# A change to a kernel

A Trainium2 kernel in Tile for eight cores. Each change is traced through the code before it is run; then its result is given, and at the end why.

## The inputs

From the reference program:

~~~python
kernel_name = 'mk_xattn_ffn_d1_seqx_r4_6dcad5'
~~~

The reference program's inputs, by name, type and shape, before any split over the cores:

~~~text
x: bfloat16 [4, 512, 512]
ctx_512: bfloat16 [4, 512, 128]
L0_xattn_W0: bfloat16 [8, 128, 64]
L0_xattn_a_self0: bfloat16 [8, 64]
L0_xattn_a_neigh0: bfloat16 [8, 64]
L0_xattn_b0: bfloat16 [8, 64]
L0_xattn_W1: bfloat16 [8, 512, 64]
L0_xattn_a_self1: bfloat16 [8, 64]
L0_xattn_a_neigh1: bfloat16 [8, 64]
L0_xattn_b1: bfloat16 [8, 64]
L0_ffn_router_w: bfloat16 [32, 512]
L0_ffn_e_bias: bfloat16 [32]
L0_ffn_W_gate: bfloat16 [32, 512, 256]
L0_ffn_W_up: bfloat16 [32, 512, 256]
L0_ffn_W_down: bfloat16 [32, 256, 512]
L0_ffn_shared_gate: bfloat16 [512, 512]
L0_ffn_shared_up: bfloat16 [512, 512]
L0_ffn_shared_down: bfloat16 [512, 512]
~~~

## The kernel

This version passes the check below. Parts that the changes do not touch are left out, as marked.

~~~python
from contextlib import ExitStack
from concourse import mybir
import concourse.bass as bass
from concourse.masks import make_identity
F32 = mybir.dt.float32
BF = mybir.dt.bfloat16
I32 = mybir.dt.int32
U32 = mybir.dt.uint32
AF = mybir.ActivationFunctionType
ALU = mybir.AluOpType
AX = mybir.AxisListType
GROUPS = [list(range(8))]
CORES = ("core_a", "core_b", "hbm")
P = 128
C = 80
NS = 4 * C
OFF = 128.0
LN_1E10 = 23.025850929940457
ABSORB_LIMIT = 0.0
def input_shard_spec():
    return {
        "x": (("core_a", "core_b"), None, None),
        "ctx_512": (("core_a", "core_b"), None, None),
        "L0_ffn_W_gate": (CORES, None, None),
        "L0_ffn_W_up": (CORES, None, None),
        "L0_ffn_W_down": (CORES, None, None),
    }
def kernel(tc, ins, outs):
    nc = tc.nc
    ins = {k: v[tuple(slice(None) for _ in v.shape)] for k, v in ins.items()}
# ... lines 31 to 33 left out
    half = pid % 2
    hall = nc.dram_tensor("h2_all", [2048, 512], BF)[:, :]
# ... lines 36 to 39 left out
    ):
        def ps_a(shape, dt=F32):
            return pp.tile(shape, dt, name="psa", tag="a", bufs=4)
        def ps_b(shape, dt=F32):
            return pp.tile(shape, dt, name="psb", tag="b", bufs=2)
        def ps_c(shape, dt=F32):
            return pp.tile(shape, dt, name="psc", tag="c", bufs=2)
        nc.scalar.preload_act_table_set("natural_log_exp_and_others")
        xg = cp.tile([P, 4, 512], BF, name="xg")
# ... lines 49 to 51 left out
        ctx = cp.tile([P, 4, P], BF, name="ctx")
        nc.sync.dma_start(out=ctx[:], in_=ins["ctx_512"][0].rearrange("(c p) f -> p c f", p=P))
        w0 = cp.tile([P, 8, 64], BF, name="w0")
        nc.sync.dma_start(out=w0[:], in_=ins["L0_xattn_W0"].rearrange("h f o -> f h o"))
        bb = cp.tile([2, 2, 512], BF, name="bb")
        nc.gpsimd.memset(bb[:], 1.0)
        arow = cp.tile([8, 2, P], BF, name="arow")
        for l in range(2):
            nc.sync.dma_start(out=bb[0:1, l, :], in_=ins["L0_xattn_b%d" % l].rearrange("h o -> (h o)").unsqueeze(0))
            for s, n in enumerate(("a_self", "a_neigh")):
                nc.sync.dma_start(out=arow[4 * s:4 * s + 4, l, :],
                                  in_=ins["L0_xattn_%s%d" % (n, l)].rearrange("(c h) o -> c (h o)", h=2))
        w1 = cp.tile([P, 4, 8, 64], BF, name="w1")
        for k in range(4):
            nc.sync.dma_start(out=w1[:, k], in_=ins["L0_xattn_W1"][:, k * P:(k + 1) * P, :].rearrange("h f o -> f h o"))
        xo = cp.tile([P, 2, 512], BF, name="xo")
        nc.sync.dma_start(out=xo[:], in_=x[0, bass.ds(half * 256, 256), :].rearrange("(j p) f -> p j f", p=P))
        rw = cp.tile([32, 512], BF, name="rw")
        nc.sync.dma_start(out=rw[:], in_=ins["L0_ffn_router_w"])
        ebias = cp.tile([P, 32], BF, name="ebias")
        nc.sync.dma_start(out=ebias[:], in_=ins["L0_ffn_e_bias"].partition_broadcast(P))
        raw = {}
        for n in ("gate", "up", "down"):
            raw[n] = cp.tile([P, 4, 512], BF, name="raw_" + n)
            nc.sync.dma_start(out=raw[n][:], in_=ins["L0_ffn_shared_" + n].rearrange("(c p) d -> p c d", p=P))
        wg = cp.tile([P, 4, 4, 256], BF, name="wg")
        wu = cp.tile([P, 4, 4, 256], BF, name="wu")
        wd = cp.tile([P, 4, 2, 512], BF, name="wd")
# ... lines 80 to 83 left out
        ones = cp.tile([P, 512], BF, name="ones")
        cst = cp.tile([P, 3], F32, name="cst")
        ident = cp.tile([P, P], BF, name="ident")
        identf = cp.tile([P, P], F32, name="identf")
        bdm = cp.tile([P, 4, 4, 2, 2], BF, name="bdm")
# ... lines 89 to 92 left out
        make_identity(nc, ident[:])
        nc.gpsimd.tensor_copy(out=identf[:], in_=ident[:])
        x1 = cp.tile([P, 2, 512], F32, name="x1")
        h2 = cp.tile([P, 2, 512], BF, name="h2")
        h2T = cp.tile([P, 4, 256], BF, name="h2T")
        def ln_stats(j):
            st = rp.tile([P, 6], F32, name="st2")
            nc.vector.bn_stats(out=st[:], in_=x1[:, j, :])
            mv2 = rp.tile([P, 2], F32, name="mv2")
            nc.vector.bn_aggr(out=mv2[:], in_=st[:])
            rs2 = rp.tile([P, 1], F32, name="rs2")
            nc.scalar.activation(out=rs2[:], in_=mv2[:, 1:2], func=AF.Ln, bias=cst[:, 0:1])
            nc.scalar.activation(out=rs2[:], in_=rs2[:], func=AF.Exp, scale=-0.5)
            return mv2, rs2
        def ln_apply(j, mv2, rs2):
            nc.vector.tensor_scalar(out=h2[:, j, :], in0=x1[:, j, :], scalar1=mv2[:, 0:1], scalar2=rs2[:],
                                    op0=ALU.subtract, op1=ALU.mult)
        def ln_transpose(j):
            pt = ps_b([P, 4, P], BF)
            for k in range(4):
                nc.tensor.transpose(out=pt[:, k, :], in_=h2[:, j, k * P:(k + 1) * P], identity=ident[:])
            nc.scalar.copy(out=h2T[:, :, j * P:(j + 1) * P], in_=pt[:])
        selall = cp.tile([P, 8, 2, 32], BF, name="selall")
        wtall = cp.tile([P, 8, 2, 32], BF, name="wtall")
        hallv = hall.rearrange("(r j p) f -> p r j f", r=8, j=2)
        gather = ExitStack()
        cc = gather.enter_context(tc.collective(replica_groups=GROUPS, shared_outs=[hall, selall[:], wtall[:]], sems=3))
        s0, s1, s2 = cc.sems
        AT = cp.tile([P, 4, 512], BF, name="AT")
        h = cp.tile([P, 4, 512], BF, name="h")
        xmax = cp.tile([P, 4], F32, name="xmax")
        mv = cp.tile([P, 2, 2], F32, name="mv")
        ssum = cp.tile([P, 2, 2], F32, name="ssum")
        var = cp.tile([P, 2], F32, name="var")
        lnv = cp.tile([P, 4], F32, name="lnv")
        kk = cp.tile([P, 4], F32, name="kk")
        nb = cp.tile([P, 4], F32, name="nb")
        rsum = cp.tile([P, 4], F32, name="rsum")
        rinv = cp.tile([P, 4], F32, name="rinv")
        VA = cp.tile([P, 2, 4], F32, name="VA")
        VH = cp.tile([P, 4], F32, name="VH")
        w0f = w0[:].rearrange("p h o -> p (h o)")
        CA = cp.tile([P, 512], BF, name="CA")
        AhT = cp.tile([P, 4, 256], BF, name="AhT")
        WT0 = cp.tile([P, 4, P], BF, name="WT0")
        WT1 = cp.tile([P, 4, 512], BF, name="WT1")
        aT = cp.tile([P, 2, 2, 4], BF, name="aT")
        BD = cp.tile([P, 2, 4, 8, 2], BF, name="BD")
        nrm = cp.tile([16, 2], F32, name="nrm")
        def junk():
            return rp.tile([P, 512], BF, name="junk")
        def row_max(g):
            gsl = slice(2 * g, 2 * g + 2)
            m1 = rp.tile([P, 2, 256], BF, name="m1")
            nc.vector.tensor_tensor(out=m1[:], in0=xg[:, gsl, 0:256], in1=xg[:, gsl, 256:512], op=ALU.max)
            m2 = rp.tile([P, 2, P], BF, name="m2")
            nc.vector.tensor_tensor(out=m2[:], in0=m1[:, :, 0:128], in1=m1[:, :, 128:256], op=ALU.max)
            nc.vector.tensor_reduce(out=xmax[:, gsl], in_=m2[:], axis=AX.X, op=ALU.max)
        def stats_dve(t):
            st = rp.tile([P, 6], F32, name="st")
            nc.vector.bn_stats(out=st[:], in_=xg[:, t, :])
            nc.vector.bn_aggr(out=mv[:, t, :], in_=st[:])
        def stats_act(t):
            nc.scalar.activation(out=junk()[:], in_=xg[:, t, :], func=AF.Identity, accum_out=ssum[:, 0, t - 2:t - 1])
            nc.scalar.activation(out=junk()[:], in_=xg[:, t, :], func=AF.Square, accum_out=ssum[:, 1, t - 2:t - 1])
        def scale_act(g):
            gsl = slice(2 * g, 2 * g + 2)
            nc.scalar.activation(out=lnv[:, gsl], in_=mv[:, :, 1] if g == 0 else var[:], func=AF.Ln, bias=cst[:, 0:1],
                                 scale=1.0 if g == 0 else 2.0 ** -18)
            nc.scalar.activation(out=kk[:, gsl], in_=lnv[:, gsl], func=AF.Exp, scale=-0.5, bias=cst[:, 1:2])
        def scale_dve(g):
            gsl = slice(2 * g, 2 * g + 2)
            nc.vector.tensor_scalar(out=kk[:, gsl].bitcast(I32), in0=kk[:, gsl].bitcast(I32), scalar1=-256, scalar2=None,
                                    op0=ALU.bitwise_and)
            nc.vector.scalar_tensor_tensor(out=nb[:, gsl], in0=kk[:, gsl], scalar=-1.0, in1=xmax[:, gsl],
                                           op0=ALU.mult, op1=ALU.mult)
        ars = {}
        def exp_row(t):
            ars[t] = rp.tile([P, 512], BF, name="ar")
            nc.scalar.activation(out=ars[t][:], in_=xg[:, t, :], func=AF.Exp, scale=kk[:, t:t + 1], bias=nb[:, t:t + 1],
                                 accum_out=rsum[:, t:t + 1])
        def norm_row(t):
            nc.vector.reciprocal(out=rinv[:, t:t + 1], in_=rsum[:, t:t + 1])
            arn = rp.tile([P, 512], BF, name="arn")
            nc.vector.tensor_scalar(out=arn[:], in0=ars[t][:], scalar1=rinv[:, t:t + 1], scalar2=None, op0=ALU.mult)
            pt = ps_b([P, 4, P], BF)
            for c in range(4):
                nc.tensor.transpose(out=pt[:, c, :], in_=arn[:, c * P:(c + 1) * P], identity=ident[:])
            return pt
        es = {}
        def elu_act(key, z):
            es[key] = rp.tile([P, 512], F32, name="e", bufs=3)
            nc.scalar.activation(out=es[key][:], in_=z[:], func=AF.Exp, bias=cst[:, 2:3])
        def elu_dve(dst, key, z):
            nc.vector.scalar_tensor_tensor(out=dst, in0=z[:], scalar=1.0, in1=es[key][:], op0=ALU.max, op1=ALU.min)
        def ctx_mm(g):
            pca = ps_c([P, 256])
            for c in range(4):
                nc.tensor.matmul(out=pca[:], lhsT=ctx[:, c, :], rhs=AT[:, c, g * 256:(g + 1) * 256], start=(c == 0), stop=(c == 3))
            return pca
        def z0_mm(t):
            nc.tensor.matmul(out=z0[t][:], lhsT=CA[:, t * P:(t + 1) * P], rhs=w0f, start=False, stop=True)
        w1f = w1[:].rearrange("p k h o -> p k (h o)")
        mean = cp.tile([P, 4], F32, name="mean")
        ml = cp.tile([P, 4], F32, name="ml")
        csq = cp.tile([P, 4, P], F32, name="csq")
        va = cp.tile([P, 2], F32, name="va")
        vh = cp.tile([P, 1], F32, name="vh")
        wn = cp.tile([1, 2], F32, name="wn")
        v1 = cp.tile([1, 3], F32, name="v1")
        need = cp.tile([1, 4], F32, name="need")
        okf = cp.tile([1, 1], I32, name="okf")
        pns = {}
        def w_transpose(c):
            pw = ps_c([P, 4, P], BF)
            for k in range(4):
                src = w0f[:, k * P:(k + 1) * P] if c < 0 else w1f[:, k, c * P:(c + 1) * P]
                nc.tensor.transpose(out=pw[:, k, :], in_=src, identity=ident[:])
            return pw
        def w_copy(c, pw, eng):
            dst = WT0[:] if c < 0 else WT1[:, c, :].rearrange("p (k f) -> p k f", k=4)
            (nc.scalar.copy if eng is nc.scalar else nc.vector.tensor_copy)(out=dst, in_=pw[:])
        def wa_norm(l):
            n, WT = (P, WT0) if l == 0 else (512, WT1)
            pw = ps_c([16, n])
            for c in range(4):
                nc.tensor.matmul(out=pw[:], lhsT=BD[:, l, c].rearrange("p h s -> p (h s)"), rhs=WT[:, c, :], start=(c == 0), stop=(c == 3))
            return pw
        def wa_square(l, pw):
            n = P if l == 0 else 512
            nc.scalar.activation(out=junk()[0:16, 0:n], in_=pw[:], func=AF.Square, accum_out=nrm[:, l:l + 1])
        def h_square(c):
            nc.scalar.activation(out=junk()[:], in_=h[:, c, :], func=AF.Square, bias=cst[:, 2:3], accum_out=VH[:, c:c + 1])
        with tc.manual_schedule(engines={mybir.EngineType.PE, mybir.EngineType.Activation, mybir.EngineType.DVE}):
            nc.vector.memset(ones[:], 1.0)
            nc.vector.memset(cst[:, 0:1], 1e-5)
            nc.vector.memset(cst[:, 1:2], LN_1E10)
            nc.vector.memset(cst[:, 2:3], -1.0)
            warm = ps_c([P, 512])
            for i in range(11):
                nc.tensor.matmul(out=warm[:], lhsT=ones[:, 0:P], rhs=ones[:], start=True, stop=True)
            z0 = [ps_a([P, 512]) for _ in range(4)]
            stats_dve(0)
            stats_act(2)
# ... lines 237 to 248 left out
            for l in range(2):
                for s in range(2):
                    nc.gpsimd.tensor_tensor(out=BD[:, l, :, :, s], in0=bdm[:].rearrange("p c d h s -> p c (d h) s")[:, :, :, s],
                                            in1=aT[:, l, s, :].unsqueeze(2).to_broadcast([P, 4, 8]), op=ALU.mult)
            pw = w_transpose(-1)
            exp_row(0)
            sq = rp.tile([P, 2], F32, name="sq")
            nc.vector.tensor_tensor(out=sq[:], in0=ssum[:, 0, :], in1=ssum[:, 0, :], op=ALU.mult)
            nc.vector.scalar_tensor_tensor(out=var[:], in0=ssum[:, 1, :], scalar=512.0, in1=sq[:], op0=ALU.mult, op1=ALU.subtract)
            w_copy(-1, pw, nc.vector)
            nc.vector.tensor_scalar(out=var[:], in0=var[:], scalar1=0.0, scalar2=None, op0=ALU.max)
            pw = w_transpose(0)
            exp_row(1)
            scale_act(1)
            pt0 = norm_row(0)
            w_copy(0, pw, nc.vector)
            pt1 = norm_row(1)
# ... lines 266 to 268 left out
            nc.vector.tensor_copy(out=AT[:, :, 0:P], in_=pt0[:])
            pw = w_transpose(1)
            nc.vector.tensor_copy(out=AT[:, :, P:2 * P], in_=pt1[:])
            w_copy(1, pw, nc.scalar)
            pca = ctx_mm(0)
            nc.gpsimd.tensor_copy(out=mean[:, 0:2], in_=mv[:, :, 0])
            nc.gpsimd.tensor_scalar(out=mean[:, 2:4], in0=ssum[:, 0, :], scalar1=1.0 / 512, scalar2=None, op0=ALU.mult)
            nc.gpsimd.tensor_tensor(out=ml[:], in0=xmax[:], in1=mean[:], op=ALU.subtract)
            nc.gpsimd.tensor_tensor(out=ml[:], in0=ml[:], in1=kk[:], op=ALU.mult)
            nc.gpsimd.tensor_scalar(out=ml[:], in0=ml[:], scalar1=-1e10, scalar2=None, op0=ALU.add)
            nc.gpsimd.tensor_tensor(out=VA[:, 0, :], in0=ml[:], in1=ml[:], op=ALU.mult)
            nc.gpsimd.tensor_scalar(out=VA[:, 0, :], in0=VA[:, 0, :], scalar1=-1.0, scalar2=None, op0=ALU.mult)
            nc.gpsimd.tensor_tensor(out=csq[:], in0=ctx[:], in1=ctx[:], op=ALU.mult)
            for w in (64, 32, 16):
                nc.gpsimd.tensor_tensor(out=csq[:, :, 0:w], in0=csq[:, :, 0:w], in1=csq[:, :, w:2 * w], op=ALU.add)
            pt2 = norm_row(2)
            nc.vector.tensor_copy(out=CA[:, 0:256], in_=pca[:])
            z0_mm(0)
            z0_mm(1)
            nc.scalar.copy(out=AT[:, :, 2 * P:3 * P], in_=pt2[:])
            pt3 = norm_row(3)
            nc.vector.tensor_copy(out=AT[:, :, 3 * P:4 * P], in_=pt3[:])
            elu_act(0, z0[0])
            elu_act(1, z0[1])
            pca = ctx_mm(1)
            nc.vector.tensor_copy(out=CA[:, 256:512], in_=pca[:])
            z0_mm(2)
            z0_mm(3)
            elu_dve(h[:, 0, :], 0, z0[0])
            pw = w_transpose(2)
            w_copy(2, pw, nc.scalar)
            elu_act(2, z0[2])
            elu_dve(h[:, 1, :], 1, z0[1])
            elu_act(3, z0[3])
            z1 = [ps_a([P, 512]) for _ in range(2)]
            for j in range(2):
                nc.tensor.matmul(out=z1[j][:], lhsT=ones[0:2, 0:P], rhs=bb[:, 1, :], start=True, stop=False)
            h_square(0)
            elu_dve(h[:, 2, :], 2, z0[2])
            elu_dve(h[:, 3, :], 3, z0[3])
            pq = [ps_b([P, 2, 256]) for _ in range(2)]
            for c in range(4):
                for q in range(4):
                    nc.tensor.matmul(out=pq[q // 2][:, q % 2, :], lhsT=h[:, c, q * P:(q + 1) * P], rhs=AT[:, c, bass.ds(half * 256, 256)],
                                     start=(c == 0 and q % 2 == 0), stop=(c == 3), skip_group_check=True)
            h_square(1)
            nc.vector.tensor_scalar(out=AhT[:, 0:2, :], in0=pq[0][:], scalar1=-1.0, scalar2=None, op0=ALU.add)
            nc.scalar.activation(out=AhT[:, 2:4, :], in_=pq[1][:], func=AF.Identity, bias=cst[:, 2:3])
            h_square(2)
            pw = w_transpose(3)
            w_copy(3, pw, nc.vector)
            nc.vector.tensor_reduce(out=VA[:, 1, :], in_=csq[:, :, 0:16], axis=AX.X, op=ALU.add)
            nc.vector.tensor_reduce(out=va[:], in_=VA[:], axis=AX.X, op=ALU.max)
            for j in range(2):
                for q in range(4):
                    nc.tensor.matmul(out=z1[j][:], lhsT=AhT[:, q, j * P:(j + 1) * P], rhs=w1f[:, q, :],
                                     start=False, stop=(q == 3))
            ys = [rp.tile([P, 512], F32, name="y") for _ in range(2)]
            elu_act("a", z1[0])
            elu_act("b", z1[1])
            pw0 = wa_norm(0)
            pw1 = wa_norm(1)
            wa_square(0, pw0)
            h_square(3)
            pv = ps_c([1, 2, P])
            for i in range(2):
                nc.tensor.transpose(out=pv[:, i, :], in_=va[:, i:i + 1], identity=identf[:])
            nc.vector.tensor_reduce(out=v1[:, 0:2], in_=pv[:], axis=AX.X, op=ALU.max)
            elu_dve(ys[0][:], "a", z1[0])
            nc.vector.scalar_tensor_tensor(out=x1[:, 0, :], in0=ys[0][:], scalar=-1.0, in1=xo[:, 0, :], op0=ALU.add, op1=ALU.add)
            wa_square(1, pw1)
            s0_ = ln_stats(0)
            nc.vector.tensor_reduce(out=vh[:], in_=VH[:], axis=AX.X, op=ALU.max)
            elu_dve(ys[1][:], "b", z1[1])
            pv = ps_c([1, P])
            nc.tensor.transpose(out=pv[:], in_=vh[:], identity=identf[:])
            pn = ps_c([1, 2, 16])
            for l in range(2):
                nc.tensor.transpose(out=pn[:, l, :], in_=nrm[:, l:l + 1], identity=identf[0:16, 0:16])
            nc.vector.scalar_tensor_tensor(out=x1[:, 1, :], in0=ys[1][:], scalar=-1.0, in1=xo[:, 1, :], op0=ALU.add, op1=ALU.add)
            nc.vector.tensor_reduce(out=v1[:, 2:3], in_=pv[:], axis=AX.X, op=ALU.max)
            nc.vector.tensor_reduce(out=wn[:], in_=pn[:], axis=AX.X, op=ALU.max)
            ln_apply(0, *s0_)
            ln_transpose(0)
            nc.vector.scalar_tensor_tensor(out=need[:, 0:2], in0=wn[:], scalar=4.0 * 1.1 * 2.0 ** 52, in1=v1[:, 1:3], op0=ALU.mult, op1=ALU.mult)
            s1_ = ln_stats(1)
            nc.vector.tensor_tensor(out=need[:, 2:3], in0=need[:, 0:1], in1=need[:, 1:2], op=ALU.max)
            nc.vector.tensor_scalar(out=need[:, 3:4], in0=need[:, 2:3], scalar1=2.0 ** 40, scalar2=v1[:, 0:1], op0=ALU.max, op1=ALU.add)
            nc.vector.tensor_scalar(out=okf[:], in0=need[:, 3:4], scalar1=ABSORB_LIMIT, scalar2=None, op0=ALU.is_le)
            ln_apply(1, *s1_)
            ln_transpose(1)
            rwT = cp.tile([P, 4, 32], BF, name="rwT")
            pt = ps_c([P, 4, 32], BF)
            for k in range(4):
                nc.tensor.transpose(out=pt[:, k, :], in_=rw[:, k * P:(k + 1) * P], identity=ident[0:32, 0:32])
            nc.scalar.copy(out=rwT[:], in_=pt[:])
        Z = cp.tile([P, 31, P], BF, name="Z")
        nc.gpsimd.memset(Z[:, 0:15, :], 0.0)
        nc.gpsimd.memset(Z[:, 15:31, :], 1.0)
        nc.gpsimd.affine_select(out=Z[:, 15, :], in_=Z[:, 15, :], compare_op=ALU.is_gt, fill=0.0, base=0,
                                pattern=[[1, P]], channel_multiplier=-1)
        nc.gpsimd.affine_select(out=Z[:, 15, :], in_=Z[:, 15, :], compare_op=ALU.not_equal, fill=-OFF, base=0,
                                pattern=[[1, P]], channel_multiplier=-1)
        iota_d = cp.tile([P, C, 16], BF, name="iota_d")
        nc.gpsimd.iota(iota_d[:], pattern=[[1, C], [0, 16]], base=-int(OFF), channel_multiplier=0,
                       allow_small_or_imprecise_dtypes=True)
        slotpos = cp.tile([P, 3], F32, name="slotpos")
        nc.gpsimd.iota(slotpos[:], pattern=[[P, 3]], base=-int(OFF), channel_multiplier=1, allow_small_or_imprecise_dtypes=True)
        emask = cp.tile([P, 3, 4], F32, name="emask")
# ... lines 378 to 383 left out
        ecnt = cp.tile([P, 3, 4], F32, name="ecnt")
# ... lines 385 to 388 left out
        esel = cp.tile([32, 32, C], BF, name="esel")
        nc.gpsimd.memset(esel[:], 1.0)
        nc.gpsimd.affine_select(out=esel[:], in_=esel[:], compare_op=ALU.is_equal, fill=0.0, base=0,
                                pattern=[[-1, 32], [0, C]], channel_multiplier=1)
        tokw = cp.tile([P, 16, 6], BF, name="tokw")
        nc.gpsimd.iota(tokw[:, :, 0], pattern=[[P, 16]], base=0, channel_multiplier=0, allow_small_or_imprecise_dtypes=True)
        nc.gpsimd.iota(tokw[:, :, 1], pattern=[[0, 16]], base=0, channel_multiplier=1, allow_small_or_imprecise_dtypes=True)
        act = cp.tile([P, 6, 2, P], BF, name="act")
        nc.gpsimd.memset(act[:], 0.0)
        sc = cp.tile([P, 2, 36], F32, name="sc")
        gs = cp.tile([P, 2, 13], F32, name="gs")
        gt = cp.tile([P, 2, 8], F32, name="gt")
        mk = cp.tile([P, 2, 36], F32, name="mk")
        mt = cp.tile([P, 2, 8], F32, name="mt")
# ... lines 403 to 405 left out
        with tc.If(ok < 1):
            with tc.sbuf_pool(name="dense", bufs=1) as fp:
                feat = fp.tile([P, 4, 512], BF, name="feat")
                hd = fp.tile([P, 4, 512], BF, name="hd")
                vT = fp.tile([P, 4, 512], BF, name="vT")
                tb = fp.tile([P, 512], F32, name="tb")
                wab = fp.tile([P, 5, 8, 2], BF, name="wab")
                wcol = fp.tile([P, 4, 2], BF, name="wcol")
                M = fp.tile([P, 4, 512], F32, name="M")
                mvd = fp.tile([P, 4, 2], F32, name="mvd")
                mh = fp.tile([P, 4], F32, name="mh")
                nc.vector.memset(mh[:], -0.5)
                for t in range(4):
                    st = fp.tile([P, 6], F32, name="std")
                    nc.vector.bn_stats(out=st[:], in_=xg[:, t, :])
                    nc.vector.bn_aggr(out=mvd[:, t, :], in_=st[:])
                rsd = fp.tile([P, 4], F32, name="rsd")
# ... lines 423 to 436 left out
                def dense(layer, kt, wts, dst):
                    w_first = 0 if layer == 0 else 1
                    with tc.For_i(0, 4, 1) as t:
                        pf = ps_a([P, 512])
                        for k in range(kt):
                            nc.tensor.matmul(out=pf[:], lhsT=vT[:, k, bass.ds(t * P, P)], rhs=wts[k], start=(k == 0), stop=(k == kt - 1))
                        nc.vector.tensor_copy(out=feat[:, bass.ds(t, 1), :], in_=pf[:].unsqueeze(1))
                    with tc.For_i(0, 8, 1) as hh:
                        nc.vector.tensor_copy(out=wcol[:, 0:kt, :], in_=wab[:, w_first:w_first + kt, bass.ds(hh, 1), :].rearrange("p k h s -> p k (h s)"))
                        pb = ps_a([P, 512])
                        for k in range(kt):
                            nc.tensor.matmul(out=pb[:], lhsT=wcol[:, k, 1:2].to_broadcast([P, P]), rhs=vT[:, k, :],
                                             start=(k == 0), stop=(k == kt - 1))
                        nc.scalar.copy(out=tb[:], in_=pb[:])
                        with tc.For_i(0, 4, 1) as t:
                            pz = ps_b([P, 1])
                            for k in range(kt):
                                nc.tensor.matmul(out=pz[:], lhsT=vT[:, k, bass.ds(t * P, P)], rhs=wcol[:, k, 0:1], start=(k == 0), stop=(k == kt - 1))
                            sv = fp.tile([P, 1], F32, name="sv")
                            nc.vector.tensor_copy(out=sv[:], in_=pz[:])
                            s_ = fp.tile([P, 512], F32, name="s_")
                            nc.vector.tensor_scalar(out=s_[:], in0=tb[:], scalar1=sv[:], scalar2=None, op0=ALU.add)
                            nc.vector.scalar_tensor_tensor(out=s_[:], in0=s_[:], scalar=0.2, in1=s_[:], op0=ALU.mult, op1=ALU.max)
                            nc.vector.tensor_tensor(out=s_[:], in0=s_[:], in1=M[:, bass.ds(t, 1), :].rearrange("p o n -> p (o n)"), op=ALU.add)
                            nm = fp.tile([P, 1], F32, name="nm")
                            nc.vector.tensor_reduce(out=nm[:], in_=s_[:], axis=AX.X, op=ALU.max, negate=True)
                            pe = fp.tile([P, 512], BF, name="pe")
                            sm = fp.tile([P, 1], F32, name="sm")
                            nc.scalar.activation(out=pe[:], in_=s_[:], func=AF.Exp, bias=nm[:], accum_out=sm[:])
                            nc.vector.reciprocal(out=sm[:], in_=sm[:])
                            nc.vector.tensor_scalar(out=pe[:], in0=pe[:], scalar1=sm[:], scalar2=None, op0=ALU.mult)
                            ptt = ps_c([P, 4, P], BF)
                            for c in range(4):
                                nc.tensor.transpose(out=ptt[:, c, :], in_=pe[:, c * P:(c + 1) * P], identity=ident[:])
                            pT = fp.tile([P, 4, P], BF, name="pT")
                            nc.vector.tensor_copy(out=pT[:], in_=ptt[:])
                            po = ps_a([P, 64])
                            nc.tensor.matmul(out=po[:], lhsT=ones[0:1, 0:P], rhs=bb[0:1, layer, bass.ds(hh * 64, 64)], start=True, stop=False)
                            for c in range(4):
                                nc.tensor.matmul(out=po[:], lhsT=pT[:, c, :], rhs=feat[:, c, bass.ds(hh * 64, 64)], start=False, stop=(c == 3))
                            ed = fp.tile([P, 64], F32, name="ed")
                            nc.scalar.activation(out=ed[:], in_=po[:], func=AF.Exp)
                            nc.vector.tensor_scalar(out=ed[:], in0=ed[:], scalar1=1.0, scalar2=-1.0, op0=ALU.min, op1=ALU.add)
                            nc.vector.tensor_tensor(out=dst[:, bass.ds(t, 1), bass.ds(hh * 64, 64)], in0=po[:].unsqueeze(1), in1=ed[:].unsqueeze(1), op=ALU.max)
# ... lines 481 to 483 left out
                nc.vector.tensor_copy(out=vT[:, 0, :], in_=ptt[:].rearrange("p c n -> p (c n)"))
                dense(0, 1, [w0[:].rearrange("p h o -> p (h o)")], hd)
                for k in range(4):
                    ptt = ps_c([P, 4, P], BF)
                    for c in range(4):
                        nc.tensor.transpose(out=ptt[:, c, :], in_=hd[:, c, k * P:(k + 1) * P], identity=ident[:])
                    nc.vector.tensor_copy(out=vT[:, k, :], in_=ptt[:].rearrange("p c n -> p (c n)"))
                yd = fp.tile([P, 4, 512], F32, name="yd")
                dense(1, 4, [w1[:, k].rearrange("p h o -> p (h o)") for k in range(4)], yd)
                nc.vector.tensor_tensor(out=x1[:], in0=yd[:, bass.ds(half * 2, 2), :], in1=xo[:], op=ALU.add)
                for j in range(2):
                    ln_apply(j, *ln_stats(j))
                    ln_transpose(j)
        stack = ExitStack()
        wp = stack.enter_context(tc.sbuf_pool(name="work", bufs=1))
        sel = wp.tile([P, 2, 32], BF, name="sel")
        wt = wp.tile([P, 2, 32], BF, name="wt")
        if True:
            i0 = 0
            for j in range(2):
                i0 += cc.remote_dma_broadcast_einops(hallv[:, :, j, :], h2[:, j, :], remote_sem=s0, repeat="R p f -> S p R f")
            lg = ps_b([P, 2, 32])
            for j in range(2):
                for k in range(4):
                    nc.tensor.matmul(out=lg[:, j, :], lhsT=h2T[:, k, j * P:(j + 1) * P], rhs=rwT[:, k, :],
                                     start=(k == 0), stop=(k == 3))
            scores = wp.tile([P, 2, 32], F32, name="scores")
# ... lines 511 to 514 left out
            pm = wp.tile([P, 2, 16], F32, name="pm")
            pa = wp.tile([P, 2, 16], F32, name="pa")
# ... lines 517 to 521 left out
            g1 = wp.tile([P, 2, 8], F32, name="g1")
            g2 = wp.tile([P, 2, 8], F32, name="g2")
# ... lines 524 to 526 left out
            gv = wp.tile([P, 2, 8], F32, name="gv")
            gr = wp.tile([P, 2, 13], F32, name="gr")
# ... lines 529 to 533 left out
            gm = wp.tile([P, 2, 8], F32, name="gm")
# ... lines 535 to 538 left out
            mvv = wp.tile([P, 2, 8], F32, name="mvv")
            mr = wp.tile([P, 2, 36], F32, name="mr")
# ... lines 541 to 543 left out
            for j in range(2):
                nc.vector.match_replace(out=mr[:, j, :], in_to_replace=mt[:, j, :], in_values=mk[:, j, :], imm_value=-2e30)
            nc.vector.tensor_scalar(out=sel[:], in0=mr[:, :, 0:32], scalar1=-2e30, scalar2=None, op0=ALU.is_equal)
            i1 = cc.remote_dma_broadcast_einops(selall[:], sel[:], remote_sem=s1, repeat="R p j e -> S p R j e")
            ws = wp.tile([P, 2, 32], F32, name="ws")
            nc.vector.tensor_tensor(out=ws[:], in0=scores[:], in1=sel[:], op=ALU.mult)
            wsum = wp.tile([P, 2], F32, name="wsum")
            nc.vector.tensor_reduce(out=wsum[:], in_=ws[:], axis=AX.X, op=ALU.add)
            nc.vector.tensor_scalar(out=wsum[:], in0=wsum[:], scalar1=1e-20, scalar2=None, op0=ALU.add)
            nc.vector.reciprocal(out=wsum[:], in_=wsum[:])
# ... lines 554 to 558 left out
            for n in ("gate", "up", "down"):
                shT[n] = wp.tile([P, 4, 512], BF, name="shT_" + n)
# ... lines 561 to 565 left out
            sact = wp.tile([P, 4, 256], BF, name="sact")
            for c in range(4):
# ... lines 568 to 572 left out
                th = rp.tile([P, 256], F32, name="th")
                nc.scalar.activation(out=th[:], in_=pg[:, 0, :], func=AF.Tanh, scale=0.5)
                nc.vector.scalar_tensor_tensor(out=th[:], in0=th[:], scalar=1.0, in1=pg[:, 0, :], op0=ALU.add, op1=ALU.mult)
                nc.vector.scalar_tensor_tensor(out=sact[:, c, :], in0=th[:], scalar=0.5, in1=pg[:, 1, :], op0=ALU.mult, op1=ALU.mult)
            cc.wait_inc(s1, i1, acquire=[selall[:]])
            cc.wait_inc(s2, i2, acquire=[wtall[:]])
            cc.wait_inc(s0, i0, acquire=[hall])
            gather.close()
        selv = selall[:].rearrange("p r j e -> p (r j) e")
# ... lines 582 to 586 left out
        posm = wp.tile([P, 4, 16], BF, name="posm")
        nc.vector.tensor_copy(out=posm[:].rearrange("p e a -> p a e"), in_=ppos[:])
        nc.scalar.copy(out=tokw[:, :, 2:6], in_=wtall[:].rearrange("p r j e -> p (r j) e")[:, :, bass.ds(pid * 4, 4)])
        D = wp.tile([P, 4, C, 16], BF, name="D", tag="d")
# ... lines 591 to 594 left out
        slot_f = wp.tile([P, 3, 6], F32, name="slot_f")
        tok = wp.tile([P, 3], I32, name="tok")
        Xg = wp.tile([P, 3, 512], BF, name="Xg")
# ... lines 598 to 606 left out
        slotw = wp.tile([P, 3], F32, name="slotw")
        for k in range(3):
            n = rows[k]
            wm = rp.tile([P, 4], F32, name="wm")
# ... lines 611 to 616 left out
        posT = wp.tile([32, 256], BF, name="posT")
        nc.vector.tensor_copy(out=posT[:], in_=ppt[:])
        eselv = esel[:].rearrange("e f c -> e (f c)")
        ST = wp.tile([P, 3, 8, 256], BF, name="ST")
# ... lines 621 to 628 left out
        XgT = wp.tile([P, 4, NS], BF, name="XgT")
# ... lines 630 to 635 left out
        Y = wp.tile([P, 3, 512], BF, name="Y")
        Yall = [wp.tile([rows[k], 8, 512], BF, name="Yall%d" % k) for k in range(3)]
        chunks = [[(0, 0, 80, 0), (1, 0, 48, 80)], [(1, 48, 32, 0), (2, 0, 80, 32), (3, 0, 16, 112)], [(3, 16, 64, 0)]]
        with tc.collective(replica_groups=GROUPS, shared_outs=[t_[:] for t_ in Yall], sems=3) as cc:
# ... lines 640 to 643 left out
            def hidden(e):
# ... lines 645 to 650 left out
                th = rp.tile([P, 2, C], F32, name="the")
# ... lines 652 to 658 left out
            incs = []
            def finish_tile(k):
                n = rows[k]
                py = ps_a([P, 512])
                steps = [(ch[0], c) for ch in chunks[k] for c in range(2)]
                for i, (e, c) in enumerate(steps):
                    nc.tensor.matmul(out=py[0:n, :], lhsT=act[:, index[(k, e)], c, 0:n], rhs=wd[:, e, c, :],
                                     start=(i == 0), stop=(i == len(steps) - 1))
                nc.scalar.activation(out=Y[0:n, k, :], in_=py[0:n, :], func=AF.Copy, scale=slotw[0:n, k:k + 1])
                incs.append(cc.remote_dma_broadcast_einops(Yall[k][:], Y[0:n, k, :], remote_sem=cc.sems[k], repeat="R p f -> S p R f"))
# ... lines 669 to 675 left out
            for k in range(3):
                cc.wait_inc(cc.sems[k], incs[k], acquire=[Yall[k][:]])
        fin = wp.tile([P, 2, 512], BF, name="fin")
        finall = [wp.tile([P, 8, 512], BF, name="finall%d" % j, tag="df"[j]) for j in range(2)]
        with tc.collective(replica_groups=GROUPS, shared_outs=[t_[:] for t_ in finall], sems=2) as cc:
# ... lines 681 to 694 left out
            for j in range(2):
                cc.wait_inc(cc.sems[j], incs[j], acquire=[finall[j][:]])
        ov = out.flatten().rearrange("(r j p f) -> p r j f", r=8, j=2, p=P)
        for j in range(2):
# ... lines 699 to 702 left out
~~~

## The check

Each version is built for the chip and then run in the instruction-level simulator with its race detector on. The run must end, and the outputs must be finite and agree with the reference within bounds. A version can fail by a data race, a semaphore race, a deadlock, NaN or inf, wrong values, a read of memory that it has not written, or a refusal by the build. The simulator fills memory that was never written with NaN and refuses most reads of bytes that still belong to an earlier tile. Tile gives a tile its slot at its first write; tiles of one tag take their slots in the order in which the code first writes them, while other ready work may be reordered; a deadlock over slots is found when the kernel is built. The race detector takes semaphore waits and drains, with what follows from them, as order. Queue order serves between TensorE's matmuls and transposes, except in the row-tile case below; on another engine it does not order a compute instruction's write after an earlier compute instruction's read, whatever the distance. It also counts as data races, when nothing orders them, two engines on one PSUM bank and 32-partition quadrant, reads included; two matmuls from different row tiles of one tiling mode into one bank and quadrant; and two Pool instructions in which different Q7 cores both read or both write the same 16 partitions, the cores being counted from each operand's start partition. A wait on an engine's compute instruction covers its earlier compute instructions. Most reads of SBUF or PSUM bytes last written under another tensor's name are refused, padding included.

## Change 1, to the kernel above

~~~diff
--- before.py
+++ after.py
@@ -17,6 +17,7 @@
 OFF = 128.0
 LN_1E10 = 23.025850929940457
 ABSORB_LIMIT = 0.0
+ORDERED = {mybir.EngineType.PE, mybir.EngineType.Activation, mybir.EngineType.DVE}
 def input_shard_spec():
     return {
         "x": (("core_a", "core_b"), None, None),
@@ -61,9 +62,9 @@
             for s, n in enumerate(("a_self", "a_neigh")):
                 nc.sync.dma_start(out=arow[4 * s:4 * s + 4, l, :],
                                   in_=ins["L0_xattn_%s%d" % (n, l)].rearrange("(c h) o -> c (h o)", h=2))
-        w1 = cp.tile([P, 4, 8, 64], BF, name="w1")
-        for k in range(4):
-            nc.sync.dma_start(out=w1[:, k], in_=ins["L0_xattn_W1"][:, k * P:(k + 1) * P, :].rearrange("h f o -> f h o"))
+        w1r = cp.tile([P, 8, 4, 64], BF, name="w1r")
+        nc.sync.dma_start(out=w1r[:], in_=ins["L0_xattn_W1"].rearrange("h (p k) o -> p h k o", k=4))
+        w1 = [w1r[:, :, k, :] for k in range(4)]
         xo = cp.tile([P, 2, 512], BF, name="xo")
         nc.sync.dma_start(out=xo[:], in_=x[0, bass.ds(half * 256, 256), :].rearrange("(j p) f -> p j f", p=P))
         rw = cp.tile([32, 512], BF, name="rw")
@@ -95,26 +96,34 @@
         x1 = cp.tile([P, 2, 512], F32, name="x1")
         h2 = cp.tile([P, 2, 512], BF, name="h2")
         h2T = cp.tile([P, 4, 256], BF, name="h2T")
-        def ln_stats(j):
+        def ln_stats_dve(j):
             st = rp.tile([P, 6], F32, name="st2")
             nc.vector.bn_stats(out=st[:], in_=x1[:, j, :])
             mv2 = rp.tile([P, 2], F32, name="mv2")
             nc.vector.bn_aggr(out=mv2[:], in_=st[:])
-            rs2 = rp.tile([P, 1], F32, name="rs2")
-            nc.scalar.activation(out=rs2[:], in_=mv2[:, 1:2], func=AF.Ln, bias=cst[:, 0:1])
-            nc.scalar.activation(out=rs2[:], in_=rs2[:], func=AF.Exp, scale=-0.5)
-            return mv2, rs2
-        def ln_apply(j, mv2, rs2):
-            nc.vector.tensor_scalar(out=h2[:, j, :], in0=x1[:, j, :], scalar1=mv2[:, 0:1], scalar2=rs2[:],
+            return mv2, rp.tile([P, 2], F32, name="rs2")
+        def ln_stats_act(s_):
+            mv2, rs2 = s_
+            nc.scalar.activation(out=rs2[:, 0:1], in_=mv2[:, 1:2], func=AF.Ln, bias=cst[:, 0:1])
+            nc.scalar.activation(out=rs2[:, 0:1], in_=rs2[:, 0:1], func=AF.Exp, scale=-0.5)
+        def ln_bias(s_):
+            mv2, rs2 = s_
+            nc.vector.scalar_tensor_tensor(out=rs2[:, 1:2], in0=mv2[:, 0:1], scalar=-1.0, in1=rs2[:, 0:1], op0=ALU.mult, op1=ALU.mult)
+        def ln_apply_act(j, s_):
+            mv2, rs2 = s_
+            nc.scalar.activation(out=h2[:, j, :], in_=x1[:, j, :], func=AF.Identity, scale=rs2[:, 0:1], bias=rs2[:, 1:2])
+        def ln_apply(j, s_):
+            mv2, rs2 = s_
+            nc.vector.tensor_scalar(out=h2[:, j, :], in0=x1[:, j, :], scalar1=mv2[:, 0:1], scalar2=rs2[:, 0:1],
                                     op0=ALU.subtract, op1=ALU.mult)
-        def ln_transpose(j):
+        def ln_transpose(j, eng):
             pt = ps_b([P, 4, P], BF)
             for k in range(4):
                 nc.tensor.transpose(out=pt[:, k, :], in_=h2[:, j, k * P:(k + 1) * P], identity=ident[:])
-            nc.scalar.copy(out=h2T[:, :, j * P:(j + 1) * P], in_=pt[:])
+            (nc.scalar.copy if eng is nc.scalar else nc.vector.tensor_copy)(out=h2T[:, :, j * P:(j + 1) * P], in_=pt[:])
         selall = cp.tile([P, 8, 2, 32], BF, name="selall")
         wtall = cp.tile([P, 8, 2, 32], BF, name="wtall")
-        hallv = hall.rearrange("(r j p) f -> p r j f", r=8, j=2)
+        hallv = [hall[j * 1024:(j + 1) * 1024, :].rearrange("(r p) f -> p r f", r=8) for j in range(2)]
         gather = ExitStack()
         cc = gather.enter_context(tc.collective(replica_groups=GROUPS, shared_outs=[hall, selall[:], wtall[:]], sems=3))
         s0, s1, s2 = cc.sems
@@ -192,7 +201,6 @@
             return pca
         def z0_mm(t):
             nc.tensor.matmul(out=z0[t][:], lhsT=CA[:, t * P:(t + 1) * P], rhs=w0f, start=False, stop=True)
-        w1f = w1[:].rearrange("p k h o -> p k (h o)")
         mean = cp.tile([P, 4], F32, name="mean")
         ml = cp.tile([P, 4], F32, name="ml")
         csq = cp.tile([P, 4, P], F32, name="csq")
@@ -206,7 +214,7 @@
         def w_transpose(c):
             pw = ps_c([P, 4, P], BF)
             for k in range(4):
-                src = w0f[:, k * P:(k + 1) * P] if c < 0 else w1f[:, k, c * P:(c + 1) * P]
+                src = w0f[:, k * P:(k + 1) * P] if c < 0 else w1[k][:, 2 * c:2 * c + 2, :]
                 nc.tensor.transpose(out=pw[:, k, :], in_=src, identity=ident[:])
             return pw
         def w_copy(c, pw, eng):
@@ -223,14 +231,16 @@
             nc.scalar.activation(out=junk()[0:16, 0:n], in_=pw[:], func=AF.Square, accum_out=nrm[:, l:l + 1])
         def h_square(c):
             nc.scalar.activation(out=junk()[:], in_=h[:, c, :], func=AF.Square, bias=cst[:, 2:3], accum_out=VH[:, c:c + 1])
-        with tc.manual_schedule(engines={mybir.EngineType.PE, mybir.EngineType.Activation, mybir.EngineType.DVE}):
+        filler = ps_c([P, 512])
+        def warm(n, cols=512):
+            for i in range(n):
+                nc.tensor.matmul(out=filler[:, 0:cols], lhsT=ones[:, 0:P], rhs=ones[:, 0:cols], start=True, stop=True)
+        with tc.manual_schedule(engines=ORDERED):
             nc.vector.memset(ones[:], 1.0)
             nc.vector.memset(cst[:, 0:1], 1e-5)
             nc.vector.memset(cst[:, 1:2], LN_1E10)
             nc.vector.memset(cst[:, 2:3], -1.0)
-            warm = ps_c([P, 512])
-            for i in range(11):
-                nc.tensor.matmul(out=warm[:], lhsT=ones[:, 0:P], rhs=ones[:], start=True, stop=True)
+            warm(11)
             z0 = [ps_a([P, 512]) for _ in range(4)]
             stats_dve(0)
             stats_act(2)
@@ -251,26 +261,51 @@
                     nc.gpsimd.tensor_tensor(out=BD[:, l, :, :, s], in0=bdm[:].rearrange("p c d h s -> p c (d h) s")[:, :, :, s],
                                             in1=aT[:, l, s, :].unsqueeze(2).to_broadcast([P, 4, 8]), op=ALU.mult)
             pw = w_transpose(-1)
+            warm(3)
             exp_row(0)
             sq = rp.tile([P, 2], F32, name="sq")
             nc.vector.tensor_tensor(out=sq[:], in0=ssum[:, 0, :], in1=ssum[:, 0, :], op=ALU.mult)
             nc.vector.scalar_tensor_tensor(out=var[:], in0=ssum[:, 1, :], scalar=512.0, in1=sq[:], op0=ALU.mult, op1=ALU.subtract)
             w_copy(-1, pw, nc.vector)
             nc.vector.tensor_scalar(out=var[:], in0=var[:], scalar1=0.0, scalar2=None, op0=ALU.max)
-            pw = w_transpose(0)
+            scale_act(1)
             exp_row(1)
-            scale_act(1)
             pt0 = norm_row(0)
-            w_copy(0, pw, nc.vector)
-            pt1 = norm_row(1)
             scale_dve(1)
             exp_row(2)
             exp_row(3)
+            pw = w_transpose(0)
             nc.vector.tensor_copy(out=AT[:, :, 0:P], in_=pt0[:])
+            pt1 = norm_row(1)
+            warm(2)
+            nc.vector.tensor_copy(out=AT[:, :, P:2 * P], in_=pt1[:])
+            w_copy(0, pw, nc.scalar)
+            pca = ctx_mm(0)
+            pt2 = norm_row(2)
+            warm(1)
+            nc.vector.tensor_copy(out=CA[:, 0:256], in_=pca[:])
+            nc.scalar.copy(out=AT[:, :, 2 * P:3 * P], in_=pt2[:])
+            z0_mm(0)
+            pt3 = norm_row(3)
+            z0_mm(1)
+            nc.vector.tensor_copy(out=AT[:, :, 3 * P:4 * P], in_=pt3[:])
+            elu_act(0, z0[0])
+            elu_act(1, z0[1])
             pw = w_transpose(1)
-            nc.vector.tensor_copy(out=AT[:, :, P:2 * P], in_=pt1[:])
+            pca = ctx_mm(1)
+            nc.vector.tensor_copy(out=CA[:, 256:512], in_=pca[:])
             w_copy(1, pw, nc.scalar)
-            pca = ctx_mm(0)
+            warm(1)
+            z0_mm(2)
+            z0_mm(3)
+            elu_dve(h[:, 0, :], 0, z0[0])
+            elu_act(2, z0[2])
+            elu_dve(h[:, 1, :], 1, z0[1])
+            elu_act(3, z0[3])
+            z1 = [ps_a([P, 512]) for _ in range(2)]
+            for j in range(2):
+                nc.tensor.matmul(out=z1[j][:], lhsT=ones[0:2, 0:P], rhs=bb[:, 1, :], start=True, stop=False)
+            h_square(0)
             nc.gpsimd.tensor_copy(out=mean[:, 0:2], in_=mv[:, :, 0])
             nc.gpsimd.tensor_scalar(out=mean[:, 2:4], in0=ssum[:, 0, :], scalar1=1.0 / 512, scalar2=None, op0=ALU.mult)
             nc.gpsimd.tensor_tensor(out=ml[:], in0=xmax[:], in1=mean[:], op=ALU.subtract)
@@ -281,87 +316,71 @@
             nc.gpsimd.tensor_tensor(out=csq[:], in0=ctx[:], in1=ctx[:], op=ALU.mult)
             for w in (64, 32, 16):
                 nc.gpsimd.tensor_tensor(out=csq[:, :, 0:w], in0=csq[:, :, 0:w], in1=csq[:, :, w:2 * w], op=ALU.add)
-            pt2 = norm_row(2)
-            nc.vector.tensor_copy(out=CA[:, 0:256], in_=pca[:])
-            z0_mm(0)
-            z0_mm(1)
-            nc.scalar.copy(out=AT[:, :, 2 * P:3 * P], in_=pt2[:])
-            pt3 = norm_row(3)
-            nc.vector.tensor_copy(out=AT[:, :, 3 * P:4 * P], in_=pt3[:])
-            elu_act(0, z0[0])
-            elu_act(1, z0[1])
-            pca = ctx_mm(1)
-            nc.vector.tensor_copy(out=CA[:, 256:512], in_=pca[:])
-            z0_mm(2)
-            z0_mm(3)
-            elu_dve(h[:, 0, :], 0, z0[0])
-            pw = w_transpose(2)
-            w_copy(2, pw, nc.scalar)
-            elu_act(2, z0[2])
-            elu_dve(h[:, 1, :], 1, z0[1])
-            elu_act(3, z0[3])
-            z1 = [ps_a([P, 512]) for _ in range(2)]
-            for j in range(2):
-                nc.tensor.matmul(out=z1[j][:], lhsT=ones[0:2, 0:P], rhs=bb[:, 1, :], start=True, stop=False)
-            h_square(0)
             elu_dve(h[:, 2, :], 2, z0[2])
             elu_dve(h[:, 3, :], 3, z0[3])
             pq = [ps_b([P, 2, 256]) for _ in range(2)]
             for c in range(4):
                 for q in range(4):
-                    nc.tensor.matmul(out=pq[q // 2][:, q % 2, :], lhsT=h[:, c, q * P:(q + 1) * P], rhs=AT[:, c, bass.ds(half * 256, 256)],
+                    nc.tensor.matmul(out=pq[q // 2][:, q % 2, :], lhsT=h[:, c, q::4], rhs=AT[:, c, bass.ds(half * 256, 256)],
                                      start=(c == 0 and q % 2 == 0), stop=(c == 3), skip_group_check=True)
+                if c == 1:
+                    pw = w_transpose(2)
+            nc.vector.tensor_reduce(out=VA[:, 1, :], in_=csq[:, :, 0:16], axis=AX.X, op=ALU.add)
+            nc.vector.tensor_reduce(out=va[:], in_=VA[:], axis=AX.X, op=ALU.max)
             h_square(1)
             nc.vector.tensor_scalar(out=AhT[:, 0:2, :], in0=pq[0][:], scalar1=-1.0, scalar2=None, op0=ALU.add)
             nc.scalar.activation(out=AhT[:, 2:4, :], in_=pq[1][:], func=AF.Identity, bias=cst[:, 2:3])
-            h_square(2)
+            w_copy(2, pw, nc.scalar)
             pw = w_transpose(3)
             w_copy(3, pw, nc.vector)
-            nc.vector.tensor_reduce(out=VA[:, 1, :], in_=csq[:, :, 0:16], axis=AX.X, op=ALU.add)
-            nc.vector.tensor_reduce(out=va[:], in_=VA[:], axis=AX.X, op=ALU.max)
+            warm(1)
             for j in range(2):
                 for q in range(4):
-                    nc.tensor.matmul(out=z1[j][:], lhsT=AhT[:, q, j * P:(j + 1) * P], rhs=w1f[:, q, :],
+                    nc.tensor.matmul(out=z1[j][:], lhsT=AhT[:, q, j * P:(j + 1) * P], rhs=w1[q],
                                      start=False, stop=(q == 3))
+            pv = ps_c([1, 2, P])
+            for i in range(2):
+                nc.tensor.transpose(out=pv[:, i, :], in_=va[:, i:i + 1], identity=identf[:])
             ys = [rp.tile([P, 512], F32, name="y") for _ in range(2)]
             elu_act("a", z1[0])
             elu_act("b", z1[1])
+            elu_dve(ys[0][:], "a", z1[0])
             pw0 = wa_norm(0)
+            nc.vector.scalar_tensor_tensor(out=x1[:, 0, :], in0=ys[0][:], scalar=-1.0, in1=xo[:, 0, :], op0=ALU.add, op1=ALU.add)
+            wa_square(0, pw0)
+            h_square(2)
+            s0_ = ln_stats_dve(0)
+            nc.vector.tensor_reduce(out=v1[:, 0:2], in_=pv[:], axis=AX.X, op=ALU.max)
             pw1 = wa_norm(1)
-            wa_square(0, pw0)
+            elu_dve(ys[1][:], "b", z1[1])
             h_square(3)
-            pv = ps_c([1, 2, P])
-            for i in range(2):
-                nc.tensor.transpose(out=pv[:, i, :], in_=va[:, i:i + 1], identity=identf[:])
-            nc.vector.tensor_reduce(out=v1[:, 0:2], in_=pv[:], axis=AX.X, op=ALU.max)
-            elu_dve(ys[0][:], "a", z1[0])
-            nc.vector.scalar_tensor_tensor(out=x1[:, 0, :], in0=ys[0][:], scalar=-1.0, in1=xo[:, 0, :], op0=ALU.add, op1=ALU.add)
+            ln_stats_act(s0_)
+            ln_bias(s0_)
+            nc.vector.scalar_tensor_tensor(out=x1[:, 1, :], in0=ys[1][:], scalar=-1.0, in1=xo[:, 1, :], op0=ALU.add, op1=ALU.add)
             wa_square(1, pw1)
-            s0_ = ln_stats(0)
+            ln_apply_act(0, s0_)
             nc.vector.tensor_reduce(out=vh[:], in_=VH[:], axis=AX.X, op=ALU.max)
-            elu_dve(ys[1][:], "b", z1[1])
+            s1_ = ln_stats_dve(1)
+            ln_transpose(0, nc.vector)
             pv = ps_c([1, P])
             nc.tensor.transpose(out=pv[:], in_=vh[:], identity=identf[:])
             pn = ps_c([1, 2, 16])
             for l in range(2):
                 nc.tensor.transpose(out=pn[:, l, :], in_=nrm[:, l:l + 1], identity=identf[0:16, 0:16])
-            nc.vector.scalar_tensor_tensor(out=x1[:, 1, :], in0=ys[1][:], scalar=-1.0, in1=xo[:, 1, :], op0=ALU.add, op1=ALU.add)
+            ln_stats_act(s1_)
             nc.vector.tensor_reduce(out=v1[:, 2:3], in_=pv[:], axis=AX.X, op=ALU.max)
             nc.vector.tensor_reduce(out=wn[:], in_=pn[:], axis=AX.X, op=ALU.max)
-            ln_apply(0, *s0_)
-            ln_transpose(0)
-            nc.vector.scalar_tensor_tensor(out=need[:, 0:2], in0=wn[:], scalar=4.0 * 1.1 * 2.0 ** 52, in1=v1[:, 1:3], op0=ALU.mult, op1=ALU.mult)
-            s1_ = ln_stats(1)
-            nc.vector.tensor_tensor(out=need[:, 2:3], in0=need[:, 0:1], in1=need[:, 1:2], op=ALU.max)
-            nc.vector.tensor_scalar(out=need[:, 3:4], in0=need[:, 2:3], scalar1=2.0 ** 40, scalar2=v1[:, 0:1], op0=ALU.max, op1=ALU.add)
-            nc.vector.tensor_scalar(out=okf[:], in0=need[:, 3:4], scalar1=ABSORB_LIMIT, scalar2=None, op0=ALU.is_le)
-            ln_apply(1, *s1_)
-            ln_transpose(1)
+            ln_apply(1, s1_)
             rwT = cp.tile([P, 4, 32], BF, name="rwT")
             pt = ps_c([P, 4, 32], BF)
             for k in range(4):
                 nc.tensor.transpose(out=pt[:, k, :], in_=rw[:, k * P:(k + 1) * P], identity=ident[0:32, 0:32])
             nc.scalar.copy(out=rwT[:], in_=pt[:])
+            nc.vector.scalar_tensor_tensor(out=need[:, 0:2], in0=wn[:], scalar=4.0 * 1.1 * 2.0 ** 52, in1=v1[:, 1:3], op0=ALU.mult, op1=ALU.mult)
+            nc.vector.tensor_tensor(out=need[:, 2:3], in0=need[:, 0:1], in1=need[:, 1:2], op=ALU.max)
+            nc.vector.tensor_scalar(out=need[:, 3:4], in0=need[:, 2:3], scalar1=2.0 ** 40, scalar2=v1[:, 0:1], op0=ALU.max, op1=ALU.add)
+            nc.vector.tensor_scalar(out=okf[:], in0=need[:, 3:4], scalar1=ABSORB_LIMIT, scalar2=None, op0=ALU.is_le)
+            ln_transpose(1, nc.scalar)
         Z = cp.tile([P, 31, P], BF, name="Z")
         nc.gpsimd.memset(Z[:, 0:15, :], 0.0)
         nc.gpsimd.memset(Z[:, 15:31, :], 1.0)
@@ -391,7 +410,7 @@
         nc.gpsimd.affine_select(out=esel[:], in_=esel[:], compare_op=ALU.is_equal, fill=0.0, base=0,
                                 pattern=[[-1, 32], [0, C]], channel_multiplier=1)
         tokw = cp.tile([P, 16, 6], BF, name="tokw")
-        nc.gpsimd.iota(tokw[:, :, 0], pattern=[[P, 16]], base=0, channel_multiplier=0, allow_small_or_imprecise_dtypes=True)
+        nc.gpsimd.iota(tokw[:, :, 0].rearrange("p (r j) -> p r j", j=2), pattern=[[P, 8], [1024, 2]], base=0, channel_multiplier=0, allow_small_or_imprecise_dtypes=True)
         nc.gpsimd.iota(tokw[:, :, 1], pattern=[[0, 16]], base=0, channel_multiplier=1, allow_small_or_imprecise_dtypes=True)
         act = cp.tile([P, 6, 2, P], BF, name="act")
         nc.gpsimd.memset(act[:], 0.0)
@@ -486,22 +505,22 @@
                 for k in range(4):
                     ptt = ps_c([P, 4, P], BF)
                     for c in range(4):
-                        nc.tensor.transpose(out=ptt[:, c, :], in_=hd[:, c, k * P:(k + 1) * P], identity=ident[:])
+                        nc.tensor.transpose(out=ptt[:, c, :], in_=hd[:, c, k::4], identity=ident[:])
                     nc.vector.tensor_copy(out=vT[:, k, :], in_=ptt[:].rearrange("p c n -> p (c n)"))
                 yd = fp.tile([P, 4, 512], F32, name="yd")
-                dense(1, 4, [w1[:, k].rearrange("p h o -> p (h o)") for k in range(4)], yd)
+                dense(1, 4, w1, yd)
                 nc.vector.tensor_tensor(out=x1[:], in0=yd[:, bass.ds(half * 2, 2), :], in1=xo[:], op=ALU.add)
                 for j in range(2):
-                    ln_apply(j, *ln_stats(j))
-                    ln_transpose(j)
+                    s_ = ln_stats_dve(j)
+                    ln_stats_act(s_)
+                    ln_apply(j, s_)
+                    ln_transpose(j, nc.scalar)
         stack = ExitStack()
         wp = stack.enter_context(tc.sbuf_pool(name="work", bufs=1))
         sel = wp.tile([P, 2, 32], BF, name="sel")
         wt = wp.tile([P, 2, 32], BF, name="wt")
         if True:
-            i0 = 0
-            for j in range(2):
-                i0 += cc.remote_dma_broadcast_einops(hallv[:, :, j, :], h2[:, j, :], remote_sem=s0, repeat="R p f -> S p R f")
+            i0 = cc.remote_dma_broadcast_einops(hallv[0], h2[:, 0, :], remote_sem=s0, repeat="R p f -> S p R f")
             lg = ps_b([P, 2, 32])
             for j in range(2):
                 for k in range(4):
@@ -545,6 +564,7 @@
                 nc.vector.match_replace(out=mr[:, j, :], in_to_replace=mt[:, j, :], in_values=mk[:, j, :], imm_value=-2e30)
             nc.vector.tensor_scalar(out=sel[:], in0=mr[:, :, 0:32], scalar1=-2e30, scalar2=None, op0=ALU.is_equal)
             i1 = cc.remote_dma_broadcast_einops(selall[:], sel[:], remote_sem=s1, repeat="R p j e -> S p R j e")
+            i0 += cc.remote_dma_broadcast_einops(hallv[1], h2[:, 1, :], remote_sem=s0, repeat="R p f -> S p R f")
             ws = wp.tile([P, 2, 32], F32, name="ws")
             nc.vector.tensor_tensor(out=ws[:], in0=scores[:], in1=sel[:], op=ALU.mult)
             wsum = wp.tile([P, 2], F32, name="wsum")
~~~

### Trace

1. Hunks, in order.
- `ORDERED` names three engines.
- `w1` [P,4,8,64] becomes `w1r` [P,8,4,64], loaded by one DMA, plus a list of four strided views.
- The LN helpers are split; `rs2` becomes [P,2]; the apply may run on Activation.
- `hallv` becomes two row halves of `hall`.
- `w1f` goes; `w_transpose` takes [P,2,64] views.
- `filler` (tag "c", 2 slots) replaces the local `warm` tile and is written at six places.
- The softmax, z0, z1 and LN sequence is reordered; `h` is read with `q::4`.
- The iota of `tokw` column 0 changes; the dense path uses `k::4`; the second half of the `hall` broadcast moves after `i1`.

2. `w1r`. The source view `"h (p k) o -> p h k o", k=4` gives p step 256, h step 32768, k step 64, o step 1. Dims k and o merge into 256 contiguous elements, so three dims remain. The destination has partitions outermost and is contiguous. Partition p of `w1[k]` holds feature 4p+k. Size is 4096 bytes per partition, as before.

3. Does the left operand use the same feature order? `lhsT=h[:, c, q::4]` has 512/4 = 128 columns, so output partition p is feature 4p+q. At q=0 the columns are 0,4,..,508; at q=3 they are 3,7,..,511. The result goes to `AhT[:, q]` through `pq[q // 2][:, q % 2, :]`, and `z1` multiplies `AhT[:, q, ...]` by `rhs=w1[q]`. Every feature is summed once. The output column order (h o) is 8*64 = 512, matching `bb`.

4. `WT1` now has permuted columns: column k*128+p is feature 4p+k. Chunk c takes heads 2c and 2c+1, which are rows (h o) c*128 to c*128+127, as `BD[:, 1, c]` expects. `wa_square` sums squares over all 512 columns, and a permutation leaves that sum alone. In dense, `hd[:, c, k::4]` gives `vT[:, k]` features 4p+k, matching `w1`. The making of `wab` and any other use of `w1` there is hidden.

5. Are the strided operands legal? `w1[q]` is [P,8,64] with steps 256 and 1; partitions come from dim 0, and the moving size is 512, one bank. `w1[k][:, 2c:2c+2, :]` has 128 elements. Stationary step 4 is inside the range the Trainium skill states for fast weight load. Element counts agree with `z1[j][:]` [P,512] and `pw[:, k, :]` [P,128]. Whether the builder compares ranks as well as counts is not shown.

6. `filler` holds one of two "c" slots from `warm(11)` until the `warm(1)` before the z1 products. Does any "c" tile then wait for itself? One slot, S, remains.
- `w_transpose(-1)` takes S; DVE's `w_copy(-1)` frees it without needing later PE work.
- `w_transpose(0)` takes S; Activation's `w_copy(0)` frees it, after `exp_row(2)` and `exp_row(3)`.
- `ctx_mm(0)` takes S; the `CA[:, 0:256]` copy frees it.
- `w_transpose(1)` takes S, and `ctx_mm(1)` is written before `w_copy(1, pw, nc.scalar)`. PE must wait there for Activation. Ahead of `w_copy(1)` Activation has `AT[:, :, 2P:3P]`, `elu_act(0)` and `elu_act(1)`; these need `pt2`, `z0_mm(0)` and `z0_mm(1)`, all ahead of `ctx_mm(1)` on PE. No cycle.
- `w_transpose(2)` at c==1 needs the second `CA` copy: done by DVE before `h`.
- `w_transpose(3)` needs Activation's `w_copy(2)`, which follows the `AhT[:, 2:4]` activation and so needs all pq products, earlier on PE. It closes too.
The uses of tag "c" in the hidden lines before `w_transpose(-1)` cannot be traced.

7. Tail of tag "c". `pv` and `pw0` take two slots. `pw1` needs one freed by `wa_square(0)` or the `v1[:, 0:2]` reduce, both before it in the code and neither waiting on it. The second `pv` takes the other; `pn` waits for `wa_square(1)`, which reads `pw1` and does not wait for `pn`. `rwT`'s `pt` waits for the `v1[:, 2:3]` or `wn` reduce. Free.

8. `ars` with `exp_row(3)` ahead of `norm_row(1)`. If `rp` has two buffers, row 3 takes row 1's slot and Activation waits for DVE's `arn` in `norm_row(1)`. Ahead of that, DVE does `scale_dve(1)` and the `AT[:, :, 0:P]` copy, which need `scale_act(1)` and `pt0`, not `exp_row(3)`. With one buffer, row 2 waits on the same instruction. The value is safe: the slot passes on only after its reader.

9. `scale_act(1)` before `exp_row(1)`: `var` is finished by the DVE `max` just above. It writes `kk[:, 2:4]`; `exp_row(1)` reads `kk[:, 1:2]`. `scale_dve(1)` precedes `exp_row(2)`, so the mask and `nb` are ready.

10. Tags "b" and "a". `pt2` waits for pt0's copy, `pt3` for pt1's, the two `pq` for pt2's Activation copy and pt3's DVE copy: all earlier. `z1` reuses slots of `z0[0]` and `z0[1]`, freed by `elu_dve` of 0 and 1 before it. Tag "e" has three slots: the fourth `elu_act(3)` follows `elu_dve` of 0. `w_transpose(2)` inside the pq accumulation clears bits only in its own bank, per the Trainium skill's zero region.

11. LN. Who writes `rs2`? `ln_stats_act` writes column 0, `ln_bias` column 1 as -mean*rs, then `ln_apply_act(0, s0_)` reads both: x*rs - mean*rs, the same value up to rounding. `ln_apply(1, s1_)` reads only column 0. A scale and bias of [P,1] on Activation are legal, as ACTIVATE takes both as pointers. In dense, `ln_apply` follows `ln_stats_act`.

12. Guard values. `h_square` 0 to 3 all precede the `vh` reduce; `nrm` columns come from `wa_square(0)` and `(1)` before `pn`; `va` is reduced after `VA` and `csq` from Pool, which Tile orders. `okf` keeps its formula.

13. `hall`. Row is j*1024 + r*128 + p. The new iota writes 128r + 1024j at (r,j): (0,0)=0, (0,1)=1024, (4,0)=512, (7,1)=1920. Multiples of 128 up to 1920 are exact in bf16, and column 1 still adds p. The token order (r j) of `selv` and `wtall` is unchanged, so an index used for the gather finds the right row. How `tok` is formed and used is hidden.

14. Broadcasts. `i0` starts from the first and `+=` adds the second before `cc.wait_inc(s0, i0, acquire=[hall])`. The two halves are disjoint rows, and `h2[:, 1, :]` is not rewritten after. The semaphore still counts both.

15. Weighing. No certain fault was reached. Slot waits at `ctx_mm(1)` are the riskiest new access, closed by `w_copy(1, pw, nc.scalar)`, whose inputs all precede `ctx_mm(1)` on PE. The remaining risks are a builder rank check on the 3-D `w1` views and the hidden lines. The forecast is a pass.

Verdict before the run: it passes the check (chance of passing: 75 in 100).

### Result

The version was refused by the build.

~~~text
AssertionError: matmul: the stationary operand (lhsT) lowers to [[2048, 128], [256, 2], [1, 64]], which must be a [K, M] pattern with exactly one free dimension (got 3 dims including the partition dim); slice or rearrange lhsT so its free dims merge (the compiler back end: "RHS AP can only have one free dimension")
~~~

## Trying a fix

Step 5 passed this operand on its element count. The message's [2048, 128], [256, 2], [1, 64] is `w1[k][:, 2 * c:2 * c + 2, :]` of `w1r`, stationary in `w_transpose`: two head runs 256 apart, which cannot merge. One contiguous 128-column run is needed; the single load can stay.

~~~diff
--- before.py
+++ after.py
@@ -65,5 +65,6 @@
         w1r = cp.tile([P, 8, 4, 64], BF, name="w1r")
         nc.sync.dma_start(out=w1r[:], in_=ins["L0_xattn_W1"].rearrange("h (p k) o -> p h k o", k=4))
-        w1 = [w1r[:, :, k, :] for k in range(4)]
+        w1c = cp.tile([P, 4, 8, 64], BF, name="w1c")
+        w1 = [w1c[:, k].rearrange("p h o -> p (h o)") for k in range(4)]
         xo = cp.tile([P, 2, 512], BF, name="xo")
         nc.sync.dma_start(out=xo[:], in_=x[0, bass.ds(half * 256, 256), :].rearrange("(j p) f -> p j f", p=P))
@@ -129,5 +130,5 @@
         s0, s1, s2 = cc.sems
         AT = cp.tile([P, 4, 512], BF, name="AT")
-        h = cp.tile([P, 4, 512], BF, name="h")
+        h = w1r[:].rearrange("p (c a) k o -> p c (a k o)", a=2)
         xmax = cp.tile([P, 4], F32, name="xmax")
         mv = cp.tile([P, 2, 2], F32, name="mv")
@@ -215,5 +216,5 @@
             pw = ps_c([P, 4, P], BF)
             for k in range(4):
-                src = w0f[:, k * P:(k + 1) * P] if c < 0 else w1[k][:, 2 * c:2 * c + 2, :]
+                src = w0f[:, k * P:(k + 1) * P] if c < 0 else w1[k][:, c * P:(c + 1) * P]
                 nc.tensor.transpose(out=pw[:, k, :], in_=src, identity=ident[:])
             return pw
@@ -261,4 +262,5 @@
                     nc.gpsimd.tensor_tensor(out=BD[:, l, :, :, s], in0=bdm[:].rearrange("p c d h s -> p c (d h) s")[:, :, :, s],
                                             in1=aT[:, l, s, :].unsqueeze(2).to_broadcast([P, 4, 8]), op=ALU.mult)
+            nc.gpsimd.tensor_copy(out=w1c[:].rearrange("p k h o -> p h k o"), in_=w1r[:])
             pw = w_transpose(-1)
             warm(3)
~~~

The Pool copy groups the heads by `k`, so each transpose reads 128 adjacent elements and the z1 products read flat [P,512] views; the feature order 4p+k stays. `h` takes over the bytes of `w1r`, so SBUF use does not grow; Tile makes its first DVE write wait for the copy. No engine cycle forms, since the copy needs only the load. Risks are hidden uses of `w1` or `h`, and slot waits on tag "c" that the refusal hid. Chance of passing: 77 in 100.

The patched version passed the check.

The pass confirms that the flat views build and that values and order hold in the simulator; it was not run on a chip. The patch cures the fault for the check, keeping the single load and the `q::4` and `k::4` reads. The try asked for one contiguous run, which is stricter than the rule: one free dimension may be strided, as in `lhsT=h[:, c, q::4]`, which this version still uses. It gives up reading the loaded tile directly: Pool makes one more copy, and the first write of `h` waits for it. A head-by-head transpose is another place to mend. No hunk was tested alone.

## Why change 1 failed

What decides is the rule the build states: a stationary operand has exactly one free dimension. The Trainium skill's tensor engine page gives a transpose as `out = in.T @ identity` and a matmul as `lhsT.T @ rhs`, so `in_` is held to it. Before the change k lay outside the heads in `w1`, so `w1f[:, k, c * P:(c + 1) * P]` was one run.

On a chip. The build refuses this version, so no program exists and nothing reaches a chip.

The trace in hindsight. Step 5 is where it went wrong. It asked "Are the strided operands legal?" and cleared the stationary side with "Stationary step 4 is inside the range". That column step belongs to `h[:, c, q::4]`, which has a single free dim. The two-head slice was tested only by its count of 128, although it has no single column step: 1 inside a head, 193 from element 63 to element 64.

The trace never worked out which operand of the transpose is stationary, nor wrote the lowered pattern. The shape of `w1r`, the slice and `in_=src` were printed and give it.

Step 5's closing doubt about ranks, and step 15's "a builder rank check on the 3-D `w1` views", pointed at the right views, but as a matter of rank rather than of a stationary operand with unmerged dims. Step 15 wrongly ranked the slot waits at `ctx_mm(1)` as riskiest; the patched version keeps that order and passes. Whether the 3-D views would be accepted as `rhs=w1[q]` stays open, since the patched version passes flat ones.

To carry over. When a change re-lays or re-slices a tile that TensorE reads, write the lowered [step, count] list of each slice used as lhsT or as a TensorE transpose's `in_`, and check that its free dims merge into one; a matching element count does not show it.
